# A change to a kernel

A Trainium2 kernel in raw Bass. Each change is traced through the code before it is run; then its result is given, and at the end why.

## The inputs

From the reference program:

~~~python
kernel_name = 'mk_seq_preln_d1_jaxref_r8_c5e590'
~~~

The reference program's inputs, by name, type and shape:

~~~text
L0_attn_x: float32 [8, 256, 256]
L0_attn_wq: float32 [256, 16, 128]
L0_attn_wk: float32 [256, 16, 128]
L0_attn_wv: float32 [256, 16, 128]
L0_attn_wo: float32 [16, 128, 256]
L0_ffn_gate_w: float32 [8, 256]
L0_ffn_w1: float32 [8, 256, 176]
L0_ffn_w3: float32 [8, 256, 176]
L0_ffn_w2: float32 [8, 176, 256]
L0_ffn_sw1: float32 [256, 352]
L0_ffn_sw3: float32 [256, 352]
L0_ffn_sw2: float32 [352, 256]
~~~

## The kernel

This version passes the check below. Parts that the changes do not touch are left out, as marked.

~~~python
from contextlib import ExitStack
import itertools
import numpy as np
import concourse.bass as bass
from concourse import mybir
F32 = mybir.dt.float32
F32R = mybir.dt.float32r
I32 = mybir.dt.int32
ALU = mybir.AluOpType
ACT = mybir.ActivationFunctionType
AX = mybir.AxisListType
P = 128
B, S, D = 8, 256, 256
N, H = 16, 128
DC = D // P
ST = S // P
G, GH = 4, 4
GW = GH * H
NT = B * ST
E, I = 8, 176
SI = 2 * I
UW = 2 * I
# ... lines 23 to 32 left out
NU = E + 2
SB = 3
S_TAIL = SI - (SB - 1) * P
E_TAIL = I - P
TOP = 2
PAIRS = TOP * B * S
NJ = (PAIRS - E) // P + E
REGION = B * S + P
XROWS = E * REGION + E * P
S1 = 4
SEQS = 7
# ... lines 44 to 49 stand in the diff
ESLOTS, NEAR = 12, 4
YSLOTS = 8
RP = 7
RAW = 1
WARM = 25
RW = D + 1
DCONST = E * E + 16 + 2 * NM + E
def build(nc, x, wq, wk, wv, wo, gate_w, w1, w3, w2, sw1, sw3, sw2, cos_t, sin_t, mask_t, ident_t,
          order_t, base_t, own_t, route_t, plan_t, zero_t, out):
    ctx = ExitStack()
    with ctx:
        def sb(name, shape, dt=F32):
            return ctx.enter_context(nc.sbuf_tensor(name, shape, dt))
        def sem(name):
            return ctx.enter_context(nc.semaphore(name))
        resid = sb("resid", [P, NT, D])
        stage = sb("stage", [P, NSTAGE, CH])
        whl = [sb(f"w_{b}", [P, G * GE + N * D], F32R) for b in ("hi", "lo")]
        ident = sb("ident", [P, P])
        xn = sb("xn", [P, ST, D])
        xnt_all = [sb(f"xnt_{b}", [P, DC * S], F32R) for b in ("hi", "lo")]
        work = sb("work", [P, 2816])
# ... lines 72 to 81 left out
        mv = sb("mv", [P, ST, 2])
        vare = sb("vare", [P, ST])
        rstd = sb("rstd", [P, ST])
# ... lines 85 to 88 left out
        xn2 = sb("xn2", [P, ST, RW])
# ... lines 90 to 116 left out
        rope_cos = work[:, 0:1024].rearrange("p (a c s) -> p a c s", a=2, c=2)
        rope_sin = work[:, 1024:2048].rearrange("p (a c s) -> p a c s", a=2, c=2)
        roped = rope_cos
        prob = [work[:, 2048 + 384 * a:2432 + 384 * a] for a in range(2)]
        US = 2 * DC * UW
# ... lines 122 to 125 left out
        UE = 2 * DC * UW
# ... lines 127 to 130 left out
        back = [whl[1][:, t * TOP * D:(t + 1) * TOP * D].bitcast(F32) for t in range(NT)]
# ... lines 132 to 136 left out
        before, behind = (route[:, a * E * E:(a + 1) * E * E].rearrange("p (i j) -> p i j", i=E) for a in range(2))
        wanted = route[:, 2 * E * E:].rearrange("p (c e) -> p c e", c=TOP)
        stage_all = stage[:, :, :].rearrange("p a b -> p (a b)")
        results_at = NEAR * RW
# ... lines 141 to 143 left out
                   for t in (stage_all[:, rows_at:rows_at + DC * P], cosn[:, :], sinn[:, :], whl[1][:, G * GE - DC * P:G * GE].bitcast(F32))]
        assert max(ends) + SB * D <= G * GE - DC * P
        xs_t = [t[:, :].rearrange("p (a c s) -> p a c s", a=2, c=DC) for t in xnt_all]
        acts_s = work[:, 1024:1024 + 2 * SI].rearrange("p (a m) -> p a m", a=2)
        act_s = [[t[:, 0:SB * P].rearrange("p (k m) -> p k m", k=SB) for t in two] for two in vbuf]
        acts_e = work[:, 2048:2048 + 4 * P].rearrange("p (a m) -> p a m", a=2)
        far = G * GE
        assert (ESLOTS - NEAR) * RW <= N * D
        x_slot = [stage_all[:, n * RW:(n + 1) * RW] for n in range(NEAR)]
        x_slot += [whl[1][:, far + n * RW:far + (n + 1) * RW].bitcast(F32) for n in range(ESLOTS - NEAR)]
        y_slot = [v_late[n // 2][:, n % 2 * D:(n % 2 + 1) * D] for n in range(4)]
# ... lines 155 to 160 stand in the diff
        plan_at = (xt2[:, :, :].rearrange("p k s -> p (k s)"), mask[:, :])
        first_tiles = work[:, 1024 - 2 * NF:1024].bitcast(I32).rearrange("p (a j) -> p a j", a=2)
        late_tiles = mask[:, D - 2 * NL:D].bitcast(I32).rearrange("p (a j) -> p a j", a=2)
        assert DCONST <= D - 2 * NL
        plan_room = (xn[:, :, :].rearrange("p t d -> p (t d)"), work[:, 1024:1728])
        xs_d = nc.dram_tensor("rows_by_expert", (XROWS, RW), F32, kind="Internal").ap()
        res_d = nc.dram_tensor("results_by_token", (PAIRS + E * (S + P), D), F32, kind="Internal").ap()
        w_d = nc.dram_tensor("weights_split", (2, P, G * GE), F32, kind="Internal").ap()
        xt_d = nc.dram_tensor("rows_transposed", (B, P, ST * D), F32, kind="Internal").ap()
        bank = [ctx.enter_context(nc.psum_tensor(f"bank{a}", [P, 512], F32)) for a in range(8)]
        def cut(a, inner):
# ... lines 172 to 178 left out
        p_turn = [cut(a, P) for a in (3, 4, 7)]
# ... lines 180 to 187 left out
        p_xe = cut(6, P)
# ... lines 189 to 267 left out
        th_done = sem("th_done")
        wtop_done = sem("wtop_done")
        xs_in = [sem(f"xs_in{a}") for a in range(XSLOTS)]
        xs_hi = sem("xs_hi")
        xs_lo = sem("xs_lo")
        us_ps = sem("us_ps")
        sil_s_done = sem("sil_s_done")
        acts_s_done = sem("acts_s_done")
        as_ps = sem("as_ps")
        as_hi = sem("as_hi")
        as_lo = sem("as_lo")
        ys_ps = sem("ys_ps")
# ... lines 280 to 285 stand in the diff
        sil_e_done = sem("sil_e_done")
        acts_e_done = sem("acts_e_done")
        ae_ps = sem("ae_ps")
        ae_hi = sem("ae_hi")
        ae_lo = sem("ae_lo")
        ye_ps = sem("ye_ps")
        ye_cp = sem("ye_cp")
        y_out = [sem(f"y_out{a}") for a in range(YSLOTS)]
        came = [sem(f"came{a}") for a in range(NT)]
        fin_first = sem("fin_first")
        fin_done = sem("fin_done")
# ... lines 297 to 303 left out
        def lo_count(n, who):
            return sum(lo_by(m) == who for m in range(n))
# ... lines 306 to 317 left out
        def add_values(g):
            for c in range(DC):
                src = wv[c * P:(c + 1) * P, g * GH:(g + 1) * GH, :].rearrange("p n h -> p (n h)")
                add_piece([(lambda t: t, src)], [(lambda t: t, wvs(0, g)[:, c], wvs(1, g)[:, c])])
        def add_output(n):
            src = wo[n:n + 2].rearrange("n h d -> h n d")
            add_piece([(lambda t: t.rearrange("p (n d) -> p n d", n=2), src)],
# ... lines 325 to 346 left out
        def add_kept(loads, width, places):
            pair = len(kept_at) % 2
            parts = [stage[:, RAW + 2 * pair + b, :].bitcast(F32R)[:, 0:width] for b in range(2)]
            add_piece(loads, [(lambda t: t[:, 0:width], parts[0], parts[1])])
            kept_at.append([(stage[0:r, RAW + 2 * pair + b, at:at + n], w_d[a, q:q + r, to:to + n])
                            for b, at, n, r, a, q, to in places])
        for u in range(2):
            for c in range(DC):
                add_kept([(lambda t: t[:, 0:UW], (sw1, sw3)[u][c * P:(c + 1) * P])], UW,
                         [(b, 0, UW, P, 0, 0, b * US + (u * DC + c) * UW) for b in range(2)])
        for n in range(0, SB, 2):
            loads, places = [], []
            for k in range(min(2, SB - n)):
                r = min(P, SI - (n + k) * P)
                loads.append((lambda t, r=r, k=k: t[0:r, k * D:(k + 1) * D], sw2[(n + k) * P:(n + k) * P + r, :]))
                places += [(b, k * D, D, r, b, 0, ends[b] + (n + k) * D) for b in range(2)]
            add_kept(loads, len(loads) * D, places)
        for e in range(E):
            for c in range(DC):
                rc = slice(c * P, (c + 1) * P)
                add_kept([(lambda t: t[:, 0:I], w1[e][rc]), (lambda t: t[:, I:UW], w3[e][rc])], UW,
                         [(b, 0, UW, P, 1, 0, e * UE + (b * DC + c) * UW) for b in range(2)])
            loads, places = [], []
            for k, r in ((0, P), (1, E_TAIL)):
                loads.append((lambda t, r=r, k=k: t[0:r, k * D:(k + 1) * D], w2[e][k * P:k * P + r, :]))
                places += [(b, k * D, D, r, 0, 0, d0 + e * DE + (2 * k + b) * D) for b in range(2)]
            places.append((0, D, D, E_TAIL, 0, 64, d0 + e * DE + 2 * D))
            add_kept(loads, 2 * D, places)
        NP = len(pieces)
        def kept_count(k):
            return sum(16 * len(kept_at[m]) for m in range(k % 2, k + 1, 2))
        def slot_of(n):
            return n % NSTAGE if n < NATT else 0
        def user_before(n):
            return max((m for m in range(n) if slot_of(m) == slot_of(n)), default=None)
# ... lines 382 to 405 left out
        def _(sp):
            x_t = x.rearrange("b (t p) d -> p (b t) d", p=P)
            sp.dma_start(resid[:, 0:ST, :], x_t[:, 0:ST, :]).then_inc(x_in, 16)
            sp.dma_start(ident[:, :], ident_t).then_inc(ident_in, 16)
            def rows_in(t):
# ... lines 411 to 413 left out
                src = xt_d[t // ST][:, t % ST * D:(t % ST + 1) * D].rearrange("p (c s) -> p c s", c=DC)
                sp.dma_start(xs_slot[t % XSLOTS], src).then_inc(xs_in[t % XSLOTS], 16)
            cleared_parts = []
            def clear(k, half):
                wait(sp, cleared, 16 * len(cleared_parts))
                rows, some = slice(k * S, min((k + 1) * S, REGION)), slice(half * E // 2, (half + 1) * E // 2)
                here = xs_d[0:E * REGION, :].rearrange("(e r) d -> e r d", e=E)[some, rows, :]
# ... lines 421 to 423 left out
            def piece_in(n):
# ... lines 425 to 427 left out
                for view, src in pieces[n][0]:
                    sp.dma_start(view(stage[:, slot_of(n), :]), src).then_inc(staged[slot_of(n)], 16)
            for n in range(NATT):
                piece_in(n)
                if n == 2:
                    for dst, src in ((cosn, cos_t), (sinn, sin_t)):
                        sp.dma_start(dst[:, :], src).then_inc(tables_in, 16)
                if n == 5:
                    sp.dma_start(mask[:, :], mask_t).then_inc(mask_in, 16)
                if n == 13:
# ... lines 438 to 441 left out
                    with nc.allow_non_contiguous_dma(reason="the router's 2048 weights are transposed"):
# ... lines 443 to 445 left out
                if n in X_AFTER:
                    b = 1 + X_AFTER.index(n)
                    sp.dma_start(resid[:, b * ST:(b + 1) * ST, :], x_t[:, b * ST:(b + 1) * ST, :]).then_inc(
# ... lines 449 to 469 left out
            sp.dma_start(xs_d[E * REGION:XROWS, :], zero_t[E * S:, :]).then_inc(cleared, 16)
# ... lines 471 to 473 left out
                sp.wait_ge(v_ps, LAST * 2 * G + 2 * (g + 1))
            def part_in(a, lo, hi, done):
                sp.dma_start(whl[a][:, lo:hi].bitcast(F32), w_d[a, :, lo:hi]).then_inc(done, 16)
            sp.wait_ge(blank, 48)
            for a in range(2):
                sp.wait_ge(kept[a], kept_count(NK - 2 + (NK + a) % 2))
            def tile_in(j):
                if j == NEAR:
                    sp.wait_ge(y_ps, B * N)
                if j >= ESLOTS:
                    sp.wait_ge(y_out[(j - ESLOTS) % YSLOTS], 16 * ((j - ESLOTS) // YSLOTS + 1))
# ... lines 485 to 491 stand in the diff
                    sp.wait_ge(xt_stored, 16 * LAST)
                    sp.dma_start(plan_at[0][:, 0:DCONST], plan_t).then_inc(first_plan_in, 16)
                free(g)
                if g == G - 1:
                    sp.wait_ge(rope_mul, B * N)
                    rows_in(1)
                    rows_in(2)
                    rows_in(3)
                if g == 0:
                    part_in(0, 0, d0, ups_in)
                else:
# ... lines 503 to 519 left out
            for j in range(NEAR, NF):
# ... lines 521 to 524 left out
            for j in range(NF, NJ):
                tile_in(j)
            def result_in(t):
                src = res_d[t * TOP * P:(t + 1) * TOP * P, :].rearrange("(p c) d -> p (c d)", c=TOP)
                sp.dma_start(back[t], src).then_inc(came[t], 16)
# ... lines 530 to 532 left out
            for n in range(YSLOTS):
                sp.wait_ge(y_out[n], 16 * len(range(n, NJ, YSLOTS)))
# ... lines 535 to 539 left out
            for t in range(NT):
# ... lines 541 to 544 left out
                sp.dma_start(out_t[:, t:t + 1, :], resid[:, t:t + 1, :]).then_inc(stored, 16)
            sp.wait_ge(stored, 16 * NT)
        @block.tensor
        def _(pe):
            def three(out, lhs, rhs, start, stop, more=False):
                for n, (a, b) in enumerate(((1, 0), (0, 0), (0, 1))):
                    mm = pe.matmul(out, lhs[a], rhs[b], start=start and n == 0, stop=stop and n == 2,
                                   skip_group_check=more)
                return mm
            def transpose_xn(b):
                pe.wait_ge(xn_done, b + 1)
                for c in range(DC):
                    for t in range(ST):
                        mm = pe.transpose(p_qk[0][:, c, t * P:(t + 1) * P],
                                          xn[:, t, c * P:(c + 1) * P], ident[:, :])
                mm.then_inc(xnt_ps, 1)
            def project(h, first=False):
                for m in range(2):
                    for c in range(DC):
# ... lines 564 to 567 left out
                        mm = three(p_qk[h % 2][:, m, :], w, [xnt[b][:, c] for b in range(2)],
                                   c == 0, c == DC - 1)
                mm.then_inc(qk_ps, 1)
            def values(unit, c, into=p_v):
                g, t = unit // 2, unit % 2
                mm = three(into[:, :], [xnt[b][:, c, t * P:(t + 1) * P] for b in range(2)],
                           [wvs(b, g)[:, c] for b in range(2)], c == 0, c == DC - 1)
                if c == DC - 1:
                    mm.then_inc(v_ps, 1)
            def scores(j):
# ... lines 578 to 583 left out
                if j < WHOLE:
                    mm = pe.matmul(p_s[a][:, 1, :], roped[:, a, 0, P:2 * P], roped[:, a, 1, :], start=True, stop=True)
                else:
                    mm = three(p_s[a][:, 1, :], [qkt[a][b][:, 0, P:2 * P] for b in range(2)],
                               [qkt[a][b][:, 1, :] for b in range(2)], True, True)
                mm.then_inc(s_ps, 1)
            def transpose_probs(h):
                for k in range(3):
                    mm = pe.transpose(p_t[:, k, :], prob[h % 2][:, k * P:(k + 1) * P], ident[:, :])
                mm.then_inc(pt_ps, 1)
            def attend(h):
                g, cols = h // GH % 2, slice(h % GH * H, (h % GH + 1) * H)
# ... lines 596 to 599 left out
            def output(h):
                for t in range(ST):
                    mm = three(p_y[:, t, :], [att[h % 2][b][:, t * P:(t + 1) * P] for b in range(2)],
                               [wos(b)[:, h, :] for b in range(2)], h == 0 and t == 0,
                               h == N - 1 and t == ST - 1, more=True)
                mm.then_inc(y_ps, 1)
# ... lines 606 to 689 left out
                up_s(1, 1)
                attended(14)
                finished(13)
                probs(15)
                up_s(2, 0)
                finished(14)
                attended(15)
                up_s(2, 1)
                up_s(3, 0)
                finished(15)
            def turn_rows(n, a):
# ... lines 701 to 707 stand in the diff
                for t in range(ST):
                    for c in range(DC):
                        mm = pe.matmul(p_gate[a][:, t, :], xt2[:, t * DC + c, :], gate_t[:, c, :], start=c == 0,
                                       stop=c == DC - 1)
                mm.then_inc(gate_ps, 1)
            def ranks(n, a):
                pe.wait_ge(routed, (n - 1) * RP + 4)
                pe.wait_ge(logit_done, n)
                first, second = member[:, 0:E], member[:, E:ST * E]
                pe.matmul(p_rank[a], order[:, 0, :], member[:, :], start=True, stop=False)
                pe.matmul(p_rank[a][:, E:ST * E], order[:, 1, :], first, start=False, stop=True)
                pe.matmul(p_total[a], order[:, 1, :], first, start=True, stop=False)
                pe.matmul(p_total[a], order[:, 1, :], second, start=False, stop=True).then_inc(rank_ps, 1)
            def up_s(t, u):
                if u == 0:
# ... lines 723 to 732 left out
                    elif t == S1:
                        pe.wait_ge(acts_e_done, NJ - 1)
# ... lines 735 to 744 left out
                elif t == S1:
                    pe.wait_ge(acts_e_done, NJ)
                else:
                    pe.wait_ge(acts_s_done, t)
                for c in range(DC):
                    mm = three(p_us(t, u)[:, 0:UW], [xs_t[b][:, t % 2, c, :] for b in range(2)],
                               [ups_s[b][:, u, c, :] for b in range(2)], c == 0, c == DC - 1)
                mm.then_inc(us_ps, 1)
            def turn_s(t):
# ... lines 754 to 760 left out
                if t == S1:
                    pe.wait_ge(ae_lo, NJ)
                for k in range(SB):
                    r = min(P, SI - k * P)
                    mm = pe.transpose(p_as[t % 2][0:r, k, :], acts_s[:, t % 2, k * P:k * P + r], ident[:, :])
                mm.then_inc(as_ps, 1)
            def down_s(t):
# ... lines 768 to 770 left out
                    pe.wait_ge(downs_in, 64)
                if t == 1:
                    pe.wait_ge(acts_s_done, 3)
                if t == S1:
                    pe.wait_ge(ye_cp, NJ)
                elif t > 1:
                    pe.wait_ge(ys_add, t - 1)
                for k in range(SB):
                    r = min(P, SI - k * P)
                    mm = three(p_yy[t % 2][:, 0:D], [act_s[t % 2][b][0:r, k, :] for b in range(2)],
                               [downs_s[b][0:r, k, :] for b in range(2)], k == 0, k == SB - 1)
                mm.then_inc(ys_ps, 1)
# ... lines 783 to 791 stand in the diff
                if j == 0:
                    pe.wait_ge(sil_s_done, S1)
                if j == 1:
                    pe.wait_ge(acts_s_done, S1)
                if j >= 2:
                    pe.wait_ge(acts_e_done, j - 1)
                for c in range(DC):
                    mm = three(p_ue[j % 2][:, 0:UW], [xe_t[b][:, j % 2, c, :] for b in range(2)],
                               [ups_e[b][:, bass.ds(e, 1), c, :] for b in range(2)], c == 0, c == DC - 1)
                mm.then_inc(ue_ps, 1)
            def turn_e(j):
                pe.wait_ge(acts_e_done, j + 1)
                for k in range(2):
                    mm = pe.transpose(p_as[j % 2][:, k, :], acts_e[:, j % 2, k * P:(k + 1) * P], ident[:, :])
                mm.then_inc(ae_ps, 1)
            def down_e(j, e):
# ... lines 808 to 815 left out
                pe.matmul(y, hi, downs_e[:, bass.ds(e, 1), 0, 0:D], start=True, stop=False)
                pe.matmul(y, hi, downs_e[:, bass.ds(e, 1), 0, D:2 * D], start=False, stop=False)
                pe.matmul(y, lo, downs_e[:, bass.ds(e, 1), 0, 0:D], start=False, stop=False)
                both = act_e[0][0:64 + E_TAIL, a, 1, :]
                pe.matmul(y, both, downs_e[0:64 + E_TAIL, bass.ds(e, 1), 1, 0:D], start=False, stop=False)
                pe.matmul(y, both, downs_e[0:64 + E_TAIL, bass.ds(e, 1), 1, D:2 * D], start=False, stop=True).then_inc(ye_ps, 1)
            def tile_expert(j):
                if j == NF:
                    pe.wait_ge(plan_done, 2)
                at = first_tiles[0:1, 0, j:j + 1] if j < NF else late_tiles[0:1, 0, j - NF:j - NF + 1]
                return nc.values_load(at, engines=(mybir.EngineType.PE,), min_val=0,
                                      max_val=E - 1, skip_runtime_bounds_check_because="an expert of the list")
# ... lines 828 to 832 left out
            for c in range(DC):
                pe.transpose(p_qk[c][:, 0, 0:P], xn[:, 0, c * P:(c + 1) * P], ident[:, :])
            pe.wait_ge(xn_done, 1)
            for c, done in enumerate((first_ps, xnt_ps)):
                pe.transpose(p_qk[c][:, 0, P:2 * P], xn[:, 1, c * P:(c + 1) * P], ident[:, :]).then_inc(done, 1)
# ... lines 838 to 856 left out
            turn_s(0)
            turn_s(1)
            pe.wait_ge(first_plan_done, 2)
            e = {}
            for j in range(2):
                e[j] = tile_expert(j)
            up_s(3, 1)
            turn_x(0)
            down_s(0)
            turn_s(2)
            pe.wait_ge(experts_in, 16 * (2 * G - 1))
# ... lines 868 to 874 stand in the diff
                if j == 0:
                    turn_s(3)
                if j < 2:
                    down_s(2 + j)
                if j == TURN:
                    pe.wait_ge(resid_done, B)
                    turn_rows(B, 2)
                if j == GATE:
                    gate_scores(B, 2)
                if j == RANK:
                    ranks(B, 2)
                if j + 2 < NJ:
# ... lines 887 to 892 left out
            turn_e(NJ - 1)
            down_e(NJ - 2, e[NJ - 2])
            up_s(S1, 1)
            down_e(NJ - 1, e[NJ - 1])
# ... lines 897 to 906 left out
        def _(dve):
            def split_lo(n):
                _, seen = pieces[n]
                dve.wait_ge(w_hi, n + 1)
                for view, hi, lo in seen:
                    op = nc.vector.tensor_tensor(lo, view(stage[:, slot_of(n), :]), hi, ALU.subtract)
                op.then_inc(w_lo[0], 1)
            def norm_stats(b):
                for t in range(ST):
                    op = nc.vector.bn_stats(stats[:, t, :], resid[:, b * ST + t, :])
                op.then_inc(stats_done, 1)
            def norm_mv(b):
                dve.wait_ge(stats_done, b + 1)
                for t in range(ST):
                    op = nc.vector.bn_aggr(mv[:, t, :], stats[:, t, :])
                op.then_inc(mv_done, 1)
            def norm_x(b):
                dve.wait_ge(rstd_done, b + 1)
                for t in range(ST):
                    op = nc.vector.tensor_scalar(xn[:, t, :], resid[:, b * ST + t, :], mv[:, t, 0:1],
                                                 rstd[:, t:t + 1], ALU.subtract, ALU.mult)
# ... lines 928 to 930 left out
            def rope_cosines(h):
                a = h % 2
                c = cosn[:, None, :].to_broadcast([P, 2, S])
                nc.vector.tensor_tensor(rope_cos[:, a], p_qk[a][:, :, :], c, ALU.mult)
            def rope_sines(h):
                a = h % 2
                for lo, hi in ((0, 64), (64, 0)):
                    sn = sinn[lo:lo + 64, None, :].to_broadcast([64, 2, S])
                    op = nc.vector.tensor_tensor(rope_sin[lo:lo + 64, a], p_qk[a][hi:hi + 64, :, :], sn,
                                                 ALU.mult)
                op.then_inc(rope_mul, 1)
            def mask_and_max(h):
                a = h % 2
                for t, cols, keys, m in ((0, slice(0, P), slice(0, P), slice(P, 2 * P)),
                                         (1, slice(P, 3 * P), slice(0, S), slice(0, S))):
# ... lines 946 to 949 left out
            def value_lo(g):
                v = vbuf[g % 2]
                nc.vector.tensor_tensor(v[1][:, :], p_v[:, :], v[0][:, :], ALU.subtract).then_inc(v_lo, 1)
            def probs_lo():
                nc.vector.tensor_tensor(pts[1][:, :, :], p_t[:, 0:2, :], pts[0][:, :, :],
                                        ALU.subtract).then_inc(pt_lo, 1)
            def att_lo(h):
                a = h % 2
                nc.vector.tensor_tensor(att[a][1][:, :], p_o[:, a, :], att[a][0][:, :],
                                        ALU.subtract).then_inc(o_lo, 1)
            def xnt_low(b):
                dve.wait_ge(xnt_hi, b + 1)
                nc.vector.tensor_tensor(xnt[1][:, :, :], p_qk[0][:, :, :], xnt[0][:, :, :],
                                        ALU.subtract).then_inc(xnt_lo, 1)
# ... lines 964 to 1019 left out
            def closing():
# ... lines 1021 to 1055 left out
                nc.vector.memset(acts_e[:, :, I:], 0.0)
# ... lines 1057 to 1059 left out
            def residual(b):
                dve.wait_ge(y_ps, b * N + N)
                here = resid[:, bass.ds(b * ST, ST), :]
                nc.vector.tensor_tensor(here, here, p_y[:, :, :], ALU.add).then_inc(resid_done, 1)
            def rows_stats(n, b):
                dve.wait_ge(resid_done, n)
                for t in range(ST):
                    op = nc.vector.bn_stats(stats[:, t, :], resid[:, bass.ds(b * ST + t, 1), :])
                op.then_inc(stats2_done, 1)
            def rows_mv(n):
                dve.wait_ge(stats2_done, n)
                for t in range(ST):
                    op = nc.vector.bn_aggr(mv[:, t, :], stats[:, t, :])
                op.then_inc(mv2_done, 1)
# ... lines 1074 to 1081 stand in the diff
                scores = pair[:, 1, :].rearrange("p (t e) -> p t e", t=ST)
                for t in range(ST):
                    op = nc.vector.tensor_tensor(above[:, t], scores[:, t, None, :].to_broadcast([P, E, E]),
                                                 scores[:, t, :, None].to_broadcast([P, E, E]), ALU.is_gt)
                op.then_inc(above_done, 1)
            def rows_rank(n):
                dve.wait_ge(routed, (n - 1) * RP + 3)
                nc.vector.tensor_reduce(rank[:, :].rearrange("p (t e) -> p t e", t=ST), later, AX.X,
                                        ALU.add).then_inc(rank_done, 1)
                dve.wait_ge(rank_done, n)
                for t in range(ST):
                    mine = slice(t * E, (t + 1) * E)
# ... lines 1094 to 1107 left out
            def rows_low(t):
                dve.wait_ge(xs_hi, t + 1)
                nc.vector.tensor_tensor(xs_t[1][:, t % 2], xs_slot[t % XSLOTS], xs_t[0][:, t % 2], ALU.subtract).then_inc(xs_lo, 1)
            def mult_s(t):
                dve.wait_ge(sil_s_done, t + 1)
                dve.wait_ge(us_ps, 2 * t + 2)
                nc.vector.tensor_tensor(acts_s[:, t % 2, :], acts_s[:, t % 2, :], p_us(t, 1)[:, 0:UW],
                                        ALU.mult).then_inc(acts_s_done, 1)
            def low_s(t):
                dve.wait_ge(as_hi, t + 1)
                for lo, hi, r in ((0, SB - 1, P), (SB - 1, SB, S_TAIL)):
                    op = nc.vector.tensor_tensor(act_s[t % 2][1][0:r, lo:hi, :], p_as[t % 2][0:r, lo:hi, :],
                                                 act_s[t % 2][0][0:r, lo:hi, :], ALU.subtract)
                op.then_inc(as_lo, 1)
            def add_s(t):
                dve.wait_ge(ys_ps, t + 1)
# ... lines 1124 to 1133 stand in the diff
                                        ALU.mult).then_inc(acts_e_done, 1)
            def low_e(j):
                dve.wait_ge(ae_hi, j + 1)
                a = j % 2
                nc.vector.tensor_tensor(act_e[1][:, a, 0, :], p_as[a][:, 0, :], act_e[0][:, a, 0, :], ALU.subtract)
                nc.vector.tensor_tensor(act_e[0][64:64 + E_TAIL, a, 1, :], p_as[a][0:E_TAIL, 1, :],
                                        act_e[0][0:E_TAIL, a, 1, :], ALU.subtract).then_inc(ae_lo, 1)
            steps_done = itertools.count(1)
            def step(op):
                op.then_inc(planned, 1)
                dve.wait_ge(planned, next(steps_done))
            def plan_tiles(which, part):
                late = which == 1
                n = NL if late else NF
# ... lines 1148 to 1163 left out
                if part == 0:
                    if late:
                        dve.wait_ge(plan_in, 16)
                        dve.wait_ge(place_done, 2 * B)
                        step(nc.vector.tensor_tensor(count, base[:, :], first_row, ALU.subtract))
                    else:
# ... lines 1170 to 1172 left out
                        step(nc.vector.scalar_tensor_tensor(count, base[:, :], -float(P - 1), first_row, ALU.add, ALU.subtract))
                    step(nc.vector.tensor_tensor(over, count[:, :, None].to_broadcast([P, E, 16]),
                                                 steps[:, None, :].to_broadcast([P, E, 16]), ALU.is_gt))
                if part == 1:
                    step(nc.vector.tensor_reduce(tiles, over, AX.X, ALU.add))
                    if late:
                        nc.vector.tensor_tensor(skip, tiles, taken[:, 1:E + 1], ALU.subtract)
                        step(nc.vector.tensor_tensor(rest, tiles, taken[:, 0:E], ALU.subtract))
                if part == 2:
                    step(nc.vector.tensor_tensor(sums, (rest if late else tiles)[:, None, :].to_broadcast([P, E, E]), upto,
                                                 ALU.mult))
                    step(nc.vector.tensor_reduce(upto_n, sums, AX.X, ALU.add))
                    if not late:
                        step(nc.vector.tensor_scalar(most[:, 1:E + 1], upto_n, float(NF), 1.0, ALU.min, ALU.mult))
                        nc.vector.tensor_tensor(taken[:, 0:E], most[:, 1:E + 1], most[:, 0:E], ALU.subtract)
# ... lines 1188 to 1190 left out
                if part == 4:
                    nc.vector.tensor_reduce(tile_x, past, AX.X, ALU.add)
                    step(nc.vector.tensor_tensor(held, past, (skip if late else tiles)[:, None, :].to_broadcast([P, n, E]),
                                                 ALU.mult))
                if part == 5:
                    step(nc.vector.tensor_reduce(tile_d, held, AX.X, ALU.add))
                    if late:
                        step(nc.vector.tensor_scalar(tile_d, tile_d, taken[:, 0:1], 1.0, ALU.subtract, ALU.mult))
                if part == 6:
                    nc.vector.tensor_scalar(result[:, 0, :], tile_x, float(E - 1), 1.0, ALU.min, ALU.mult).then_inc(done, 1)
                    step(nc.vector.scalar_tensor_tensor(tile_a, tile_d, -float(P), tile_r, ALU.mult, ALU.add))
                    nc.vector.scalar_tensor_tensor(result[:, 1, :], tile_x, float(REGION), tile_a, ALU.mult,
                                                   ALU.add).then_inc(done, 1)
            def finish(t):
                dve.wait_ge(came[t], 16)
                nc.vector.scalar_tensor_tensor(resid[:, t, :], back[t][:, 0:D], wtop[:, 0, t:t + 1], resid[:, t, :],
                                               ALU.mult, ALU.add).then_inc(fin_last, 1)
                dve.wait_ge(fin_last, 2 * (t - BY_POOL) + 1)
                nc.vector.scalar_tensor_tensor(resid[:, t, :], back[t][:, D:], wtop[:, 1, t:t + 1], resid[:, t, :],
                                               ALU.mult, ALU.add).then_inc(fin_last, 1)
# ... lines 1211 to 1217 left out
            for c, (ready, done) in enumerate(((first_hi, first_lo), (xnt_hi, xnt_lo))):
                dve.wait_ge(ready, 1)
                nc.vector.tensor_tensor(xnt[1][:, c, :], p_qk[c][:, 0, :], xnt[0][:, c, :], ALU.subtract).then_inc(done, 1)
# ... lines 1221 to 1252 left out
            rows_stats(B, LAST)
            rows_mv(B)
            low_s(0)
            mult_s(2)
            low_s(1)
            mult_s(3)
            low_x(0)
            low_s(2)
            add_s(0)
            mult_e(0)
            add_s(1)
# ... lines 1264 to 1269 stand in the diff
                    rows_low(S1 + (j - NJ + 4) // 2)
                if j > 0:
                    mult_e(j)
                if j < 2:
                    add_s(j + 2)
                if j >= 1:
                    low_e(j - 1)
                if j == TURN - 1:
                    rows_norm(B, LAST)
                if j == GATE + 1:
                    compare(B)
# ... lines 1281 to 1288 left out
                if j == NF:
                    dve.wait_ge(th_done, 1)
                    nc.vector.tensor_scalar(wtop[:, 0, :], th, 0.5, 0.5, ALU.mult, ALU.add)
                    nc.vector.tensor_scalar(wtop[:, 1, :], th, -0.5, 0.5, ALU.mult, ALU.add).then_inc(wtop_done, 1)
            low_e(NJ - 1)
# ... lines 1294 to 1309 left out
        def _(act):
            def split_hi(n):
# ... lines 1312 to 1317 left out
                for view, hi, lo in seen:
                    op = nc.scalar.copy(hi, view(stage[:, slot_of(n), :]))
                op.then_inc(w_hi, 1)
            def values_hi(unit, out=p_v):
                dst = (vbuf[unit // 2 % 2][0], v_late[unit // 2 % 2])[unit % 2]
                nc.scalar.copy(dst[:, :], out[:, :]).then_inc(v_hi, 1)
            def qkt_high(h):
                a = h % 2
                nc.scalar.copy(qkt[a][0][:, :, :], roped[:, a]).then_inc(qkt_hi, 1)
            def exps(j, h):
                a = h % 2
                for t, c in ((0, slice(0, P)), (1, slice(P, 3 * P))):
# ... lines 1330 to 1337 left out
            def xnt_high(b):
                act.wait_ge(xnt_ps, b + 1)
                nc.scalar.copy(xnt[0][:, :, :], p_qk[0][:, :, :]).then_inc(xnt_hi, 1)
            def sequence(b):
                j0 = b * N
                soon = int(b is LAST)
                for h in range(12 if b is LAST else N):
                    act.wait_ge(pt_ps, j0 + h + 1)
                    nc.scalar.copy(pt_late[:, :], p_t[:, 2, :])
                    nc.scalar.copy(pts[0][:, :, :], p_t[:, 0:2, :]).then_inc(pt_hi, 1)
# ... lines 1348 to 1363 left out
                    nc.scalar.copy(att[h % 2][0][:, :], p_o[:, h % 2, :]).then_inc(o_hi, 1)
# ... lines 1365 to 1371 left out
                    if b is FIRST and h == 9:
                        act.wait_ge(order_in, 16)
                        nc.scalar.copy(order[:, :, :], xt2[:, 0:2, :]).then_inc(order_set, 1)
            def closing():
                j0 = LAST * N
                def probs_high(h):
                    act.wait_ge(pt_ps, j0 + h + 1)
                    nc.scalar.copy(pt_late[:, :], p_t[:, 2, :])
                    nc.scalar.copy(pts[0][:, :, :], p_t[:, 0:2, :]).then_inc(pt_hi, 1)
# ... lines 1381 to 1383 left out
                def attended(h):
                    act.wait_ge(o_ps, j0 + h + 1)
                    nc.scalar.copy(att[h % 2][0][:, :], p_o[:, h % 2, :]).then_inc(o_hi, 1)
# ... lines 1387 to 1406 left out
            def rows_turned(n, a):
                act.wait_ge(xt2_ps, n)
                nc.scalar.copy(xt2[:, :, :], p_turn[a][:, :, :]).then_inc(xt2_cp, 1)
            def logits(n, a):
                act.wait_ge(gate_ps, n)
                nc.scalar.copy(pair[:, 1, :], p_gate[a].rearrange("p t e -> p (t e)")).then_inc(logit_done, 1)
            def rows_high(t):
# ... lines 1414 to 1419 left out
                nc.scalar.copy(xs_t[0][:, t % 2], xs_slot[t % XSLOTS]).then_inc(xs_hi, 1)
            def silu_s(t):
                act.wait_ge(us_ps, 2 * t + 1)
                if t in (2, 3):
                    act.wait_ge(as_ps, t - 1)
                nc.scalar.activation(acts_s[:, t % 2, :], p_us(t, 0)[:, 0:UW], ACT.Silu).then_inc(sil_s_done, 1)
            def high_s(t):
                act.wait_ge(as_ps, t + 1)
                if t == 1:
                    act.wait_ge(o_ps, B * N)
                for lo, hi, r in ((0, SB - 1, P), (SB - 1, SB, S_TAIL)):
# ... lines 1431 to 1438 stand in the diff
            def high_e(j):
                act.wait_ge(ae_ps, j + 1)
                nc.scalar.copy(act_e[0][:, j % 2], p_as[j % 2][:, 0:2, :]).then_inc(ae_hi, 1)
            def result(j):
                act.wait_ge(ye_ps, j + 1)
                if j >= YSLOTS:
                    act.wait_ge(y_out[j % YSLOTS], 16 * (j // YSLOTS))
                nc.scalar.copy(y_slot[j % YSLOTS], p_yy[j % 2][:, 0:D]).then_inc(ye_cp, 1)
            def copy_rows():
                act.wait_ge(xn2_done, B)
                nc.scalar.copy(twin[:, :, 0:D], xn2[:, :, 0:D]).then_inc(twin_done, 1)
# ... lines 1450 to 1459 left out
            for c, (ready, done) in enumerate(((first_ps, first_hi), (xnt_ps, xnt_hi))):
                act.wait_ge(ready, 1)
                nc.scalar.copy(xnt[0][:, c, :], p_qk[c][:, 0, :]).then_inc(done, 1)
# ... lines 1463 to 1487 left out
            for j in range(NJ):
                if j + 1 < NJ:
# ... lines 1490 to 1492 left out
                if j in (NJ - 4, NJ - 2):
                    rows_high(S1 + (j - NJ + 4) // 2)
# ... lines 1495 to 1510 left out
            high_e(NJ - 1)
            silu_s(S1)
            result(NJ - 2)
            result(NJ - 1)
# ... lines 1515 to 1526 left out
        def _(pool):
            def rsqrt(ready_sem, step_sem, done_sem, count, n):
                pool.wait_ge(ready_sem, count)
                nc.gpsimd.tensor_scalar(vare[:, 0:n], mv[:, 0:n, 1], EPS, 1.0, ALU.add, ALU.mult).then_inc(step_sem, 1)
                pool.wait_ge(step_sem, count)
                nc.gpsimd.tensor_tensor(rstd[:, 0:n], vare[:, 0:n], mhalf[:, 0:n], ALU.pow).then_inc(done_sem, 1)
            def low(h):
                a = h % 2
                nc.gpsimd.tensor_tensor(qkt[a][1][:, :, :], roped[:, a], qkt[a][0][:, :, :],
                                        ALU.subtract).then_inc(qkt_lo, 1)
            def sequence(b):
                j0 = b * N
                soon = int(b is LAST)
                for h in range(13 if b is LAST else N):
# ... lines 1541 to 1563 left out
                    if b is not FIRST:
                        if h == 0 and b > 1:
                            send(xn2[:, 1, :], 1, 1)
# ... lines 1567 to 1575 left out
                        if h + soon == 12:
                            pool.wait_ge(own_done, 3 * b - 2)
                            pool.wait_ge(routed, b * RP - 1)
                            send(xn2[:, 0, :], 0, 0)
                        if b is LAST and h == 11:
                            send(xn2[:, 1, :], 0, 1)
                        if b is LAST and h == 12:
                            second_place(b)
                            pool.wait_ge(own_done, 3 * b - 1)
                            send(xn2[:, 0, :], 1, 0)
                            send(xn2[:, 1, :], 1, 1)
                            next_own(b)
                            pool.wait_ge(xt_stored, 16 * b)
                        if b is not LAST and h == 13:
                            send(xn2[:, 1, :], 0, 1)
                        if h == 15:
                            pool.wait_ge(own_done, 3 * b - 1)
                            send(xn2[:, 0, :], 1, 0)
# ... lines 1594 to 1601 left out
            def split_lo(n):
                _, seen = pieces[n]
                pool.wait_ge(w_hi, n + 1)
                for view, hi, lo in seen:
                    op = nc.gpsimd.tensor_tensor(lo, view(stage[:, slot_of(n), :]), hi, ALU.subtract)
                op.then_inc(w_lo[1], 1)
            def store_turned(n, b):
                pool.wait_ge(xt2_cp, n)
                pool.dma_start(xt_d[bass.ds(b, 1)].rearrange("b p f -> p (b f)"),
                               xt2[:, :, :].rearrange("p k s -> p (k s)")).then_inc(xt_stored, 16)
            def later_first(n):
                pool.wait_ge(above_done, n)
                for t in range(ST):
                    op = nc.gpsimd.tensor_tensor(later[:, t], above[:, t], behind, ALU.mult)
                op.then_inc(routed, 1)
            def sooner_first(n):
                for t in range(ST):
                    op = nc.gpsimd.tensor_tensor(sooner[:, t], above[:, t].rearrange("p i j -> p j i"), before, ALU.mult)
                op.then_inc(routed, 1)
                pool.wait_ge(routed, (n - 1) * RP + 2)
                nc.gpsimd.tensor_tensor(later, later, sooner, ALU.subtract).then_inc(routed, 1)
# ... lines 1623 to 1625 left out
            def weigh(n):
                pool.wait_ge(place_done, 2 * n - 1)
                nc.gpsimd.tensor_tensor(prod[:, :, :, :], pick[:, None, :, :].to_broadcast([P, 2, TOP, ST * E]),
                                        pair[:, :, None, :].to_broadcast([P, 2, TOP, ST * E]), ALU.mult).then_inc(routed, 1)
            def address(n, b):
# ... lines 1631 to 1633 left out
                nc.gpsimd.tensor_tensor(gaps[:, bass.ds(b * ST, ST)], red[:, 1, 0, :], red[:, 1, 1, :],
                                        ALU.subtract).then_inc(routed, 1)
            def first_place(n):
                wait(pool, own_done, 3 * (n - 1))
                nc.gpsimd.tensor_copy(xn2[:, :, D].bitcast(I32), own[:, :]).then_inc(own_done, 1)
            def second_place(n):
                pool.wait_ge(scattered, 64 * n - 32)
                nc.gpsimd.tensor_scalar(xn2[:, :, D].bitcast(I32), own[:, :], 1.0, 1.0, ALU.add,
                                        ALU.mult).then_inc(own_done, 1)
            def next_own(n):
                pool.wait_ge(own_done, 3 * n - 1)
                nc.gpsimd.tensor_scalar(own[:, :], own[:, :], float(TOP * S), 1.0, ALU.add, ALU.mult).then_inc(own_done, 1)
            def send(row, c, t):
                nc.gpsimd.indirect_dma_start(
                    out=xs_d, out_offset=bass.IndirectOffsetOnAxis(ap=slot[:, c, t:t + 1], axis=0),
                    in_=row, in_offset=None).then_inc(scattered, 16)
            def results_out(j, tiles):
                pool.wait_ge(ye_cp, tiles)
                nc.gpsimd.indirect_dma_start(
                    out=res_d, out_offset=bass.IndirectOffsetOnAxis(ap=x_slot[j % ESLOTS][:, D:RW].bitcast(I32), axis=0),
# ... lines 1654 to 1675 left out
            for c, rows in enumerate((xn2, twin)):
                op = nc.gpsimd.tensor_scalar(rows[:, :, D].bitcast(I32), own[:, :], float(c), 1.0, ALU.add, ALU.mult)
# ... lines 1678 to 1695 left out
            for n in range(TOP * ST):
                pool.wait_ge(ye_cp, 10 + n)
                send((xn2, twin)[n // ST][:, n % ST, :], n // ST, n % ST)
            for j in range(9, NJ):
                if j + TOP * ST >= NJ:
                    pool.wait_ge(us_ps, 2 * S1 + 1 + j + TOP * ST - NJ)
                results_out(j, min(j + 1 + TOP * ST, NJ))
            for t in range(BY_POOL):
                pool.wait_ge(scaled_done, t + 1)
                pool.wait_ge(ys_add, t + 1)
                nc.gpsimd.tensor_tensor(resid[:, t, :], resid[:, t, :], scaled[t % XSLOTS][:, 0:D], ALU.add).then_inc(fin_first, 1)
                pool.wait_ge(fin_first, t + 1)
                nc.gpsimd.tensor_tensor(resid[:, t, :], resid[:, t, :], scaled[t % XSLOTS][:, D:], ALU.add).then_inc(fin_done, 1)
def shape_constants():
# ... lines 1710 to 1713 left out
    row, col = np.arange(P)[:, None], np.arange(P)[None, :]
    diagonal = np.where(col <= row, 0.0, MASKED)
    def every(row):
        return np.broadcast_to(np.asarray(row, np.float32), (P, len(row))).copy()
# ... lines 1718 to 1747 left out
~~~

## The check

Each version is built for the chip and then run in the instruction-level simulator with its race detector on. The run must end, and the outputs must be finite and agree with the reference within bounds. A version can fail by a data race, a semaphore race, a deadlock, NaN or inf, wrong values, a read of memory that it has not written, or a refusal by the build. The simulator fills memory that was never written with NaN and refuses most reads of bytes that still belong to an earlier tile.

## Change 1, to the kernel above

~~~diff
--- before.py
+++ after.py
@@ -44,6 +44,7 @@
 NF = (TOP * SEQS * S - E * (P - 1) + P - 1) // P
 NL = NJ - NF
 NM = max(NF, NL)
+BY_BLOCKS = [j in (5, 7, 9, 11) or j >= NF + 4 and j % 3 > 0 for j in range(NJ)]
 TURN, GATE, RANK = 3, 4, 9
 BY_POOL = 12
 XSLOTS = 4
@@ -155,6 +156,16 @@
         y_slot += [stage_all[:, results_at + n * D:results_at + (n + 1) * D] for n in range(YSLOTS - 4)]
         scaled = [stage_all[:, n * TOP * D:(n + 1) * TOP * D] for n in range(XSLOTS)]
         assert XSLOTS * TOP * D <= rows_at
+        x_turn = work[:, 2560:2560 + D]
+        QW = D // 4
+        def by_channel(row):
+            return row.rearrange("p (q c s) -> p c q s", q=4, c=DC)
+        def got_count(j):
+            return sum(80 if BY_BLOCKS[i] else 16 for i in range(j % ESLOTS, j + 1, ESLOTS))
+        def turned_by_dve(j):
+            return sum(BY_BLOCKS[:j + 1])
+        def turned_by_pe(j):
+            return j + 1 - turned_by_dve(j)
         twin = work[:, DC * P:DC * P + ST * RW].rearrange("p (t d) -> p t d", t=ST)
         xe_t = [t[:, :, :].rearrange("p a (c s) -> p a c s", c=DC) for t in qkt[0]]
         act_e = [t[:, :, :].rearrange("p a (k s) -> p a k s", k=2) for t in qkt[1]]
@@ -280,6 +291,7 @@
         ys_add = sem("ys_add")
         x_got = [sem(f"x_got{a}") for a in range(ESLOTS)]
         xe_ps = sem("xe_ps")
+        x_turned = sem("x_turned")
         xe_hi = sem("xe_hi")
         xe_lo = sem("xe_lo")
         ue_ps = sem("ue_ps")
@@ -485,7 +497,15 @@
                 at = first_tiles[0:1, 1, j:j + 1] if j < NF else late_tiles[0:1, 1, j - NF:j - NF + 1]
                 row = nc.values_load(at, engines=(mybir.EngineType.SP,), min_val=0,
                                      max_val=XROWS - P, skip_runtime_bounds_check_because="a tile of the list")
-                sp.dma_start(x_slot[j % ESLOTS], xs_d[bass.ds(row, P), :]).then_inc(x_got[j % ESLOTS], 16)
+                if BY_BLOCKS[j]:
+                    for q in range(4):
+                        src = xs_d[bass.ds(row, P), q * QW:(q + 1) * QW].rearrange("(k i) s -> i k s", k=4)
+                        sp.dma_start(x_slot[j % ESLOTS][32 * q:32 * q + 32, 0:D].rearrange("p (k s) -> p k s", k=4),
+                                     src).then_inc(x_got[j % ESLOTS], 16)
+                    with nc.allow_non_contiguous_dma(reason="a word of each row"):
+                        sp.dma_start(x_slot[j % ESLOTS][:, D:RW], xs_d[bass.ds(row, P), D:RW]).then_inc(x_got[j % ESLOTS], 16)
+                else:
+                    sp.dma_start(x_slot[j % ESLOTS], xs_d[bass.ds(row, P), :]).then_inc(x_got[j % ESLOTS], 16)
             for g in range(G):
                 if g == 2:
                     sp.wait_ge(gate_ps, LAST)
@@ -701,7 +721,7 @@
                 pe.wait_ge(xn2_done, n)
                 for t in range(ST):
                     for c in range(DC):
-                        mm = pe.transpose(p_turn[a][:, t * DC + c, :], xn2[:, t, c * P:(c + 1) * P], ident[:, :])
+                        mm = pe.transpose(p_turn[a][:, t * DC + c, :], by_channel(xn2[:, t, 0:D])[:, c], ident[:, :])
                 mm.then_inc(xt2_ps, 1)
             def gate_scores(n, a):
                 pe.wait_ge(xt2_cp, n)
@@ -783,9 +803,9 @@
             def turn_x(j):
                 if j >= 1:
                     pe.wait_ge(xe_lo, j)
-                pe.wait_ge(x_got[j % ESLOTS], 16 * (j // ESLOTS + 1))
+                pe.wait_ge(x_got[j % ESLOTS], got_count(j))
                 for c in range(DC):
-                    mm = pe.transpose(p_xe[:, c, :], x_slot[j % ESLOTS][:, c * P:(c + 1) * P], ident[:, :])
+                    mm = pe.transpose(p_xe[:, c, :], by_channel(x_slot[j % ESLOTS][:, 0:D])[:, c], ident[:, :])
                 mm.then_inc(xe_ps, 1)
             def up_e(j, e):
                 pe.wait_ge(xe_lo, j + 1)
@@ -868,7 +888,7 @@
             up_e(0, e[0])
             down_s(1)
             for j in range(NJ):
-                if j + 1 < NJ:
+                if j + 1 < NJ and not BY_BLOCKS[j + 1]:
                     turn_x(j + 1)
                 if j > 0:
                     up_e(j, e[j])
@@ -1074,8 +1094,9 @@
             def rows_norm(n, b):
                 dve.wait_ge(rstd2_done, n)
                 for t in range(ST):
-                    op = nc.vector.tensor_scalar(xn2[:, t:t + 1, 0:D], resid[:, bass.ds(b * ST + t, 1), :], mv[:, t, 0:1],
-                                                 rstd[:, t:t + 1], ALU.subtract, ALU.mult)
+                    op = nc.vector.tensor_scalar(by_channel(xn2[:, t, 0:D]),
+                                                 resid[:, b * ST + t, :].rearrange("p (c q s) -> p c q s", c=DC, q=4),
+                                                 mv[:, t, 0:1], rstd[:, t:t + 1], ALU.subtract, ALU.mult)
                 op.then_inc(xn2_done, 1)
             def compare(n):
                 dve.wait_ge(logit_done, n)
@@ -1124,10 +1145,18 @@
                 if t >= BY_POOL:
                     dve.wait_ge(fin_last, 2 * (t - BY_POOL) + 2)
                 nc.vector.tensor_tensor(resid[:, t, :], resid[:, t, :], p_yy[t % 2][:, 0:D], ALU.add).then_inc(ys_add, 1)
+            def turn_blocks(j):
+                dve.wait_ge(x_got[j % ESLOTS], got_count(j))
+                nc.vector.transpose(x_turn.rearrange("p (c k i) -> p k c i", c=DC, k=4),
+                                    x_slot[j % ESLOTS][:, 0:D].rearrange("p (k c s) -> p k c s", k=4, c=DC)).then_inc(x_turned, 1)
             def low_x(j):
                 dve.wait_ge(xe_hi, j + 1)
-                nc.vector.tensor_tensor(xe_t[1][:, j % 2], p_xe[:, 0:DC, :], xe_t[0][:, j % 2],
-                                        ALU.subtract).then_inc(xe_lo, 1)
+                if BY_BLOCKS[j]:
+                    nc.vector.tensor_tensor(xe_t[1][:, j % 2], x_turn.rearrange("p (c s) -> p c s", c=DC), xe_t[0][:, j % 2],
+                                            ALU.subtract).then_inc(xe_lo, 1)
+                else:
+                    nc.vector.tensor_tensor(xe_t[1][:, j % 2], p_xe[:, 0:DC, :], xe_t[0][:, j % 2],
+                                            ALU.subtract).then_inc(xe_lo, 1)
             def mult_e(j):
                 dve.wait_ge(sil_e_done, j + 1)
                 nc.vector.tensor_tensor(acts_e[:, j % 2, 0:I], acts_e[:, j % 2, 0:I], p_ue[j % 2][:, I:UW],
@@ -1264,6 +1293,8 @@
             for j in range(NJ):
                 if j + 1 < NJ:
                     low_x(j + 1)
+                if j + 2 < NJ and BY_BLOCKS[j + 2]:
+                    turn_blocks(j + 2)
                 if j == 0:
                     low_s(3)
                 if j in (NJ - 4, NJ - 2):
@@ -1431,8 +1462,13 @@
                     op = nc.scalar.copy(act_s[t % 2][0][0:r, lo:hi, :], p_as[t % 2][0:r, lo:hi, :])
                 op.then_inc(as_hi, 1)
             def high_x(j):
-                act.wait_ge(xe_ps, j + 1)
-                nc.scalar.copy(xe_t[0][:, j % 2], p_xe[:, 0:DC, :]).then_inc(xe_hi, 1)
+                if BY_BLOCKS[j]:
+                    act.wait_ge(x_turned, turned_by_dve(j))
+                    act.wait_ge(ue_ps, j - 1)
+                    nc.scalar.copy(xe_t[0][:, j % 2], x_turn.rearrange("p (c s) -> p c s", c=DC)).then_inc(xe_hi, 1)
+                else:
+                    act.wait_ge(xe_ps, turned_by_pe(j))
+                    nc.scalar.copy(xe_t[0][:, j % 2], p_xe[:, 0:DC, :]).then_inc(xe_hi, 1)
             def silu_e(j):
                 act.wait_ge(ue_ps, j + 1)
                 nc.scalar.activation(acts_e[:, j % 2, 0:I], p_ue[j % 2][:, 0:I], ACT.Silu).then_inc(sil_e_done, 1)
~~~

### Trace

1. The hunks in the diff's order.
- `BY_BLOCKS`: `NF` = (3584 − 1016 + 127)//128 = 21, `NJ` = 31 + 8 = 39. The block tiles are 5, 7, 9, 11, 25, 26, 28, 29, 31, 32, 34, 35, 37, 38.
- `x_turn` is `work[:, 2560:2816]` and `QW` = 64; `by_channel` and three counting helpers are added.
- New semaphore `x_turned`.
- `tile_in`: five DMAs for a block tile.
- `turn_rows` and `turn_x`: permuted reads; `turn_x` waits `got_count(j)`.
- The PE loop skips `turn_x` for block tiles.
- `rows_norm` writes permuted rows and drops `bass.ds` on `resid`.
- DVE: `turn_blocks` is added and `low_x` gains two forms; the loop calls `turn_blocks(j + 2)`.
- ACT: `high_x` gains two forms.

2. Row layout. `by_channel(xn2[:, t, 0:D])` has position q·64 + c·32 + s, and the source view is "(c q s)". Position q·64+c·32+s therefore holds channel c·128+q·32+s. Both sides have shape [128, 2, 4, 32]. `turn_rows` reads plane c as (q, s), in channel order again, so `xt2`, the gate scores and `xt_d` keep their values. `copy_rows` copies the permuted row whole, and `send` scatters whole rows. Column D is outside the permutation.

3. Block load. For q, `src` is rows (k i), columns 64q..64q+63, seen as [32, 4, 64]; the destination is partitions 32q..32q+31, seen as [32, 4, 64]. Thus slot[32q+i, 64k+32c+s] = row 32k+i, channel c·128+32q+s. Both patterns keep the SBUF partition in dim 0, as the Trainium skill's DMA page demands, and the last dim is contiguous. All 256 columns of all 128 partitions are filled; the fifth DMA fills column D, so no NaN is left.

4. Block transpose. The input view is (k, c, s) and the output view is (k, c, i) over "(c k i)". The Vector page gives independent 32×32 transposes. Block (k, c) in quadrant q gives x_turn[32q+s, c·128+32k+i] = slot[32q+i, k, c, s] = row 32k+i, channel c·128+32q+s. That is channel on partitions and token on the free dim, exactly what `p_xe[:, c, :]` holds in the other path. Each view has three free dims; operands are fp32 in SBUF. The skill does not say that 4-byte elements are refused for this op, nor that they are accepted, so some build risk stays open.

5. PE operand. `by_channel(...)[:, c]` is [128, 4 (step 64), 32], a two-dim free pattern of 128 elements read into a [128, 128] output. The hardware operand has room for these dims. Whether the builder's transpose compares ranks cannot be seen here; the element count agrees.

6. `got_count`. Slot 5: tiles 5 (80), 17 (16), 29 (80) give 80, 96, 176. Slot 1: 1 (16), 13 (16), 25 (80), 37 (80) give 16, 32, 112, 192. Can increments of tile j+12 fill a wait for tile j? `tile_in(j+12)` waits `y_out` of tile j, which follows `results_out(j)`, `ye_cp`, `down_e(j)`, and hence the turn of j. Each wait is the full total of everything issued so far, so the five DMAs sharing one semaphore are all complete when it passes. The index column read by `results_out` is covered through the same chain.

7. Can PE counts go wrong? For plain j, `turned_by_pe(j)` counts plain tiles through j. Tile 6: 7 − 1 = 6, and turns 0, 1, 2, 3, 4, 6 are six. Tile 27: 28 − 6 = 22 turns. `turned_by_dve(5)` = 1, and for 26 it is 6. The final tile 38 gives 14. The numbers agree with the issue order on each engine.

8. `x_turn` reuse, consecutive tiles 25 and 26. DVE iteration 23 issues `turn_blocks(25)`. Iteration 24 issues `low_x(25)`, waiting `xe_hi` ≥ 26, then `turn_blocks(26)`. ACT's read for 25 is complete at that wait. DVE's own read precedes the overwrite in its strict FIFO; that is write after read on one engine, not the stale read-after-write the Vector page warns of. `low_x(25)` reads transposed data after ACT waited `x_turned` and raised `xe_hi`, so that read-after-write is closed by semaphores.

9. `xe_t` reuse. A block `high_x(j)` waits `ue_ps` ≥ j − 1, the completion of `up_e(j-2)`, the reader of the same half. For j = 26 that is 25, i.e. `up_e(24)`. The earlier `low_x(24)` finished before `up_e(24)` began through `xe_lo`. `low_x(26)` writes the lo half after `xe_hi`, which carries the same order. For a plain tile after a block, `turn_x(27)` waits `xe_lo` ≥ 27 and is issued after `up_e(25)`, so the copy remains ordered.

10. Space in `work`. `prob[1]` is 2432:2816 and overlaps `x_turn`. The first write is `turn_blocks(5)`, after `x_got[5]`; SP reached tile 5 only past `if j == NEAR: sp.wait_ge(y_ps, B * N)`, so every probability was already transposed and attended. `acts_e` ends at 2048+512 = 2560, touching but not overlapping. `acts_s` ends at 1728 and `twin` at 770. Names in lines 122–136 are omitted and cannot be placed.

11. Deadlock. DVE iteration j waits for tile j+2 before `mult_e(j)`. Tile 25 at iteration 23 needs `y_out` of tile 13, whose `results_out(13, 18)` needs `ye_cp` 18, that is tile 17: long past. Tiles 38 and 37 need results 26 and 25, with `ye_cp` 31 and 30, at iterations 36 and 35. Tiles 5 to 11 have no `y_out` wait. ACT's wait `ue_ps` ≥ j−1 concerns `up_e(j-2)`, which needs `xe_lo` j−1 only. The cycle does not close. Omitted SP lines 503–519 stand before tile 4; what they wait for is not visible.

12. `resid[:, b * ST + t, :]` in `rows_norm`: might b be a runtime value, given `bass.ds` elsewhere? `norm_stats` and `norm_x` index `resid` in the same plain form, but whether their b is the same kind is set in omitted lines. This is a residual build risk. The `[P, 1]` scalars are still valid for the four-dim view.

13. Slot overwrite. DVE now reads `x_slot`; SP's refill of tile j+12 is behind `y_out`, behind `xe_lo` through PE, ACT and Pool. The lost PE `x_got` wait for a block tile leaves no printed access unguarded.

14. Weighing: layout, counts and reuse all agree. The riskiest new access is the single `x_turn` buffer at 25/26, closed by `dve.wait_ge(xe_hi, j + 1)` in `low_x`. Remaining doubt is with builder acceptance of the transpose patterns and the plain index. The forecast is a pass.

Verdict before the run: it passes the check (chance of passing: 77 in 100).

### Result

The version was refused by the build.

~~~text
AssertionError: matmul: the stationary operand (lhsT) lowers to [[514, 128], [64, 4], [1, 32]], which must be a [K, M] pattern with exactly one free dimension (got 3 dims including the partition dim); slice or rearrange lhsT so its free dims merge (the compiler back end: "RHS AP can only have one free dimension")
  line 567, in build: @block.tensor
  line 875, in _: sequence(b)
  line 684, in sequence: turn_rows(b, soon)
  line 724, in turn_rows: mm = pe.transpose(p_turn[a][:, t * DC + c, :], by_channel(xn2[:, t, 0:D])[:, c], ident[:, :])
~~~

## Trying a fix

The message concerns the stationary operand in `turn_rows`. `[514, 128]` is the partition dim: `ST * RW` = 2 · 257. `[64, 4]` and `[1, 32]` are q and s of the change's `by_channel`, whose "(q c s)" layout leaves c between them, so they cannot merge. Step 5 of the trace asked only for room and element count. `turn_x` has the same slip. A repair needs each plane in one stride while 64 adjacent columns still hold all of quadrant q. Layout "(m c)" does both: position 2m + c holds channel 128c + m, and columns 64q to 64q + 63 hold m = 32q to 32q + 31. Changing the helper cures both transposes; the norm's write and the block transpose's read must follow. The norm's `resid` slice also returns to its earlier `bass.ds` form, because of step 12's doubt.

~~~diff
--- before.py
+++ after.py
@@ -160,5 +160,5 @@
         QW = D // 4
         def by_channel(row):
-            return row.rearrange("p (q c s) -> p c q s", q=4, c=DC)
+            return row.rearrange("p (m c) -> p c m", c=DC)
         def got_count(j):
             return sum(80 if BY_BLOCKS[i] else 16 for i in range(j % ESLOTS, j + 1, ESLOTS))
@@ -1095,6 +1095,6 @@
                 dve.wait_ge(rstd2_done, n)
                 for t in range(ST):
-                    op = nc.vector.tensor_scalar(by_channel(xn2[:, t, 0:D]),
-                                                 resid[:, b * ST + t, :].rearrange("p (c q s) -> p c q s", c=DC, q=4),
+                    op = nc.vector.tensor_scalar(xn2[:, t:t + 1, 0:D].rearrange("p o (m c) -> p o c m", c=DC),
+                                                 resid[:, bass.ds(b * ST + t, 1), :].rearrange("p o (c m) -> p o c m", c=DC),
                                                  mv[:, t, 0:1], rstd[:, t:t + 1], ALU.subtract, ALU.mult)
                 op.then_inc(xn2_done, 1)
@@ -1149,5 +1149,5 @@
                 dve.wait_ge(x_got[j % ESLOTS], got_count(j))
                 nc.vector.transpose(x_turn.rearrange("p (c k i) -> p k c i", c=DC, k=4),
-                                    x_slot[j % ESLOTS][:, 0:D].rearrange("p (k c s) -> p k c s", k=4, c=DC)).then_inc(x_turned, 1)
+                                    x_slot[j % ESLOTS][:, 0:D].rearrange("p (k s c) -> p k c s", k=4, c=DC)).then_inc(x_turned, 1)
             def low_x(j):
                 dve.wait_ge(xe_hi, j + 1)
~~~

Each PE operand now has one free dim, step 2 and count 128, as the message asks. The block transpose reads slot position 64k + 2s + c, which is row 32k + i, channel 128c + 32q + s, so both paths give the same planes. No semaphore or count changes. The new risk is the step of 2 in the Vector transpose's input. The refusal also hid whether the build takes its three free dims of fp32. A pass is more likely than not. Chance of passing: 66 in 100.

The patched version failed with a data race.

~~~text
RaceCondition: Single-core race (core 0)
WRITE(work) without proper synchronization with prior op READ(work) which is DVE instruction #1651, but this WRITE is only synchronized with DVE instructions through #1647.
Prior Instruction I-11957 : DVE TensorTensor wait:S[xe_hi]>=26 out=[dt.float32r@qkt_lo0_set+256:[[512, 128], [1, 256]]] in=[dt.float32@work_set+2560:[[2816, 128], [1, 256]], dt.float32r@qkt_hi0_set+256:[[512, 128], [1, 256]]] op=AluOpType.subtract  update:S[xe_lo]++1
Current Instruction I-11959 : DVE StreamTranspose wait:S[x_got2]>=112 out=[dt.float32@work_set+2560:[[2816, 128], [32, 4], [128, 2], [1, 32]]] in=[dt.float32@stage_set+514:[[2560, 128], [64, 4], [1, 2], [2, 32]]]  update:S[x_turned]++1
~~~

### A second try, on top of the first

The first fault is gone: the build accepts the operands, the Vector transpose with step 2 included. A race that the refusal hid now shows. Both instructions use `x_turn` at `work` + 2560. The prior READ, `wait:S[xe_hi]>=26`, is `low_x(25)`; the WRITE, `wait:S[x_got2]>=112`, is `turn_blocks(26)`, since slot 2 counts 16 + 16 + 80. DVE iteration 24 issues them in that order. The `xe_hi` wait orders ACT's read only. Step 8 let queue order cover DVE's own read, but the check wants a wait on its completion. Each `low_x` raises `xe_lo` once, so that of tile j − 1 brings it to j. Waiting for j inside `turn_blocks(j)` covers every earlier reader, the pairs 28/29, 31/32, 34/35 and 37/38 included; `work` shows no room for a second buffer.

~~~diff
--- before.py
+++ after.py
@@ -1147,4 +1147,5 @@
                 nc.vector.tensor_tensor(resid[:, t, :], resid[:, t, :], p_yy[t % 2][:, 0:D], ALU.add).then_inc(ys_add, 1)
             def turn_blocks(j):
+                dve.wait_ge(xe_lo, j)
                 dve.wait_ge(x_got[j % ESLOTS], got_count(j))
                 nc.vector.transpose(x_turn.rearrange("p (c k i) -> p k c i", c=DC, k=4),
~~~

The loop issues `low_x(j - 1)` just before `turn_blocks(j)`, so count j needs only work already queued and cannot deadlock. The next increment comes from `low_x(j)`, which is issued after this wait, so the count brings no semaphore race. Slot refills and both halves of `xe_t` stay ordered through `xe_lo`, `ue_ps` and `y_out`. What remains is a hidden fault in the later tiles or the closing phase, in lines left out. Chance of passing: 85 in 100.

The patched version passed the check.

The run confirms that one free dim cures the refusal and the wait cures the race (not run on a chip). The `bass.ds` hunk, never run alone, is unproven. For tile 7 the wait orders `low_x(6)`, which reads no `x_turn`; it gives up `turn_blocks(j)` starting before `low_x(j - 1)` completes. Two corrections: step 5 also raised "compares ranks"; and "no room" is unsupported, as the printed `work` names leave 1728:2048 between `acts_s` and `acts_e`, wide enough for a second buffer, though left-out lines may place other views there.

## Why change 1 failed

In a plain matmul or transpose (no `perf_mode`), a stationary operand must have exactly one free dimension once the free dims that can merge have merged. That rule comes from the build's message. Before the change both PE transposes read a contiguous run of `P` columns, which met it.

The race has a second rule: the check counts one Vector instruction's read as ordered before a later Vector write only when a semaphore wait or an explicit drain says so, whatever the queue order. Before the change a tile passed through `p_xe`, which PE refilled behind `pe.wait_ge(xe_lo, j)`. The block path skipped that wait.

On a chip. The build refuses this version, so no program exists and nothing reaches a chip.

The trace in hindsight. Step 5 named the free pattern of `by_channel(...)[:, c]` correctly, then cleared it because "The hardware operand has room for these dims". That took the general size of an operand for the rule of a stationary one. Its remaining doubt was about ranks compared with the output, which was not the issue. The shape was new to this operand, and that alone called for a check that its dims merge.

Step 8 picked the right pair of tiles, 25 and 26, and the right hazard, then accepted "strict FIFO" as the order. The last block reader of `x_turn` before the overwrite is `low_x(25)` itself, and `dve.wait_ge(xe_hi, j + 1)` stands in front of that read, so it cannot cover it. Step 14 repeated the claim with "closed by".

Step 14 put the build doubt on the DVE transpose patterns and the plain index. The patched version keeps the "p k c i" output and an input view of the same rank, so those are accepted. It drops the plain index `resid[:, b * ST + t, :]`, so the patched runs do not test that index in `rows_norm`. Step 2's channel arithmetic holds, but it judged values only. Step 11 says that `up_e(j-2)` "needs `xe_lo` j-1 only"; in the later tiles it also waits for `acts_e_done`, an earlier product of the same pipeline, so its finding of no deadlock stands.

To carry over. When a change permutes the data given to a TensorE transpose or matmul as stationary operand, write out its step and count pairs and check that the free dims merge into one. An interleave with the fixed index innermost leaves one strided dim, while one with it between two others leaves two. When a change adds a single buffer that one engine both reads and refills, find the wait that counts the read's own completion; a wait placed before the read does not.
